# A change to a kernel

A Trainium2 kernel in raw Bass. Each change is traced through the code before it is run; then its result is given, and at the end why.

## The inputs

From the reference program:

~~~python
kernel_name = 'mk_gnn_preln_d4_gnn_r32_5c0426'
~~~

The reference program's inputs, by name, type and shape:

~~~text
x: float32 [3125, 128]
src: int32 [100000]
dst: int32 [100000]
L0_gnn_W: float32 [128, 128]
L0_gnn_b: float32 [128]
L1_gnn_Ws: float32 [3, 128, 128]
L1_gnn_Wd: float32 [3, 128, 128]
L1_gnn_att_s: float32 [3, 4, 32]
L1_gnn_att_d: float32 [3, 4, 32]
L1_gnn_b: float32 [3, 128]
L2_gnn_M_w: float32 [128, 256]
L2_gnn_M_b: float32 [128]
L2_gnn_U_w: float32 [128, 1664]
L2_gnn_U_b: float32 [128]
L2_gnn_bn_gamma: float32 [128]
L2_gnn_bn_beta: float32 [128]
L3_gnn_W1_neigh: float32 [128, 128]
L3_gnn_W1_root: float32 [128, 128]
L3_gnn_b1: float32 [128]
L3_gnn_W2_neigh: float32 [128, 128]
L3_gnn_W2_root: float32 [128, 128]
L3_gnn_b2: float32 [128]
~~~

## The kernel

This version passes the check below. Parts that the changes do not touch are left out, as marked.

~~~python
from contextlib import ExitStack
import concourse.bass as bass
from concourse import mybir
ALU = mybir.AluOpType
ACT = mybir.ActivationFunctionType
F32 = mybir.dt.float32
BF16 = mybir.dt.bfloat16
F16 = mybir.dt.float16
I32 = mybir.dt.int32
P = 128
D = 128
H = 4
C = D // H
HC = C + 1
GATW = H * HC
BIG = 1.5e38
NEG_SLOPE, GAT_EPS = 0.2, 1e-16
LN_EPS, BN_EPS, STD_EPS, PNA_DELTA = 1e-5, 1e-5, 1e-30, 2.5
MEAN0, GAT, PNA, MEAN1, MEAN2 = "mean0", "gat", "pna", "mean1", "mean2"
KINDS = [MEAN0, GAT, GAT, GAT, PNA, MEAN1, MEAN2]
GAT_FIRST, PNA_PASS, OUT_PASS = 1, 4, 6
NORMED = [0, 1, 4, 5]
SLOTS = 4
BT = 5
ROWS_SLOTS = 2
class Pass:
    def __init__(self, number, kind, lane, before):
        self.number, self.kind = number, kind
        self.steps = 7 if kind == PNA else 14
        self.by_pe = {GAT: 1, PNA: 0}.get(kind, 2)
        self.hots = 5 if kind == GAT else 25
        self.by_dma = self.steps - self.by_pe
        self.groups = lane // self.steps
        self.rounds = self.groups // SLOTS
        self.table_w = H * HC + 2 * H if kind == GAT else D
        self.step_w = {PNA: 3 * D, GAT: self.table_w}.get(kind, D)
        self.gather_at = D if kind == PNA else 0
        self.state_w = {PNA: 4 * D, GAT: GATW + H}.get(kind, D)
        self.ops = 1 if kind in (MEAN0, MEAN1, MEAN2) else 2
        self.updates = self.groups * self.steps * self.ops
        b = before
        self.gathers0 = b.gathers0 + b.rounds * b.by_dma * 16 if b else 0
        self.groups0 = b.groups0 + b.groups if b else 0
        self.steps0 = (b.steps0 + b.updates if b else 0) + 1
        self.rows0 = b.rows0 + b.groups // ROWS_SLOTS * 16 if b else 0
        self.pe_groups0 = b.pe_groups0 + (b.groups if b.by_pe else 0) if b else 0
        self.src_bc0 = b.src_bc0 + (b.groups // 2 * 16 if b.by_pe else 0) if b else 0
        self.hots0_gat = b.hots0_gat + (b.groups * b.hots if b.kind == GAT else 0) if b else 0
        self.hots0 = b.hots0 + (b.groups * b.hots if b.by_pe else 0) if b else 0
        self.splits0 = b.splits0 + (5 if b.by_pe else 0) if b else 0
        self.small0 = b.small0 + (12 * b.groups if b.kind == GAT else 0) if b else 0
        self.exps0 = b.exps0 + (b.groups if b.kind == GAT else 0) if b else 0
    def gathered(self, rnd):
        return self.gathers0 + self.by_dma * 16 + rnd * (self.by_dma * 16)
    def updated(self, rnd, s):
        n = self.steps * self.ops
        return rnd * (SLOTS * n) + (self.steps0 + (s + 1) * n)
def build(nc, x, src, dst, W0, b0, Ws, Wd, att_s, att_d, gat_b, M_w, M_b, U_w, U_b, gamma, beta,
          W1n, W1r, b1, W2n, W2r, b2, out):
    N, E = x.shape[0], src.shape[0]
    NT = 25
    NP = N // NT
    NN = P * NT
    NB = NT // BT
    MID = N // 2
    LANE = 784
    EP = P * LANE
    LAST_LANE = E - (P - 1) * LANE
    HI = NN // P
    assert N == NP * NT and NP <= P and 0 < LAST_LANE <= LANE and LANE % (14 * SLOTS) == 0
    passes = []
    for n, kind in enumerate(KINDS):
        passes.append(Pass(n, kind, LANE, passes[-1] if passes else None))
    GMAX = max(SLOTS * p.steps * p.step_w for p in passes)
    RMAX = max(ROWS_SLOTS * p.steps * p.state_w for p in passes)
    TW = max(p.table_w for p in passes)
    with ExitStack() as ctx:
        def sb(name, shape, dt=F32):
            return ctx.enter_context(nc.sbuf_tensor(name, shape, dt))
        def ps(name, shape):
            return ctx.enter_context(nc.psum_tensor(name, shape, F32))
        def sem(name):
            return ctx.enter_context(nc.semaphore(name))
        table_d = {w: nc.dram_tensor(f"table{w}", (NN, w), F32).ap() for w in {p.table_w for p in passes}}
        rows_d = {w: nc.dram_tensor(f"rows{w}", (EP, w), F32).ap() for w in {p.state_w for p in passes}}
        start_ad_d = nc.dram_tensor("start_ad", (EP + NN, H), F32).ap()
        pe_src_d = nc.dram_tensor("pe_src_d", (2 * LANE // 14 * P,), F16).ap()
        degree_d = nc.dram_tensor("degree", (NN,), F32).ap()
        start_d = nc.dram_tensor("start", (NN,), F32).ap()
        last_d = nc.dram_tensor("last", (NN,), F32).ap()
        xt = sb("xt", [P, NT, D])
        hT = sb("hT", [P, NT, P])
        root = sb("root", [P, NT, D])
        ring = sb("ring", [P, GMAX + RMAX])
        side = sb("side", [P, max(LANE * H, NT * (GATW + H))])
        pick = sb("pick", [P, NN])
        src_i = sb("src_i", [P, LANE], I32)
        dst_i = sb("dst_i", [P, LANE], I32)
        keep = sb("keep", [P, 2, LANE])
        fresh = sb("fresh", [P, LANE])
        src_win = sb("src_win", [P, SLOTS, 14], I32)
        keep_win = sb("keep_win", [P, SLOTS, 2, 14])
        iota_lo = sb("iota_lo", [P, P])
        zeros_b = sb("zeros_b", [P, P], BF16)
        ident = sb("ident", [P, P])
        ones = sb("ones", [P, P])
        before = sb("before", [P, P])
        lane_last = sb("lane_last", [P, 2])
        node_id = sb("node_id", [P, NT])
        same = sb("same", [P, 2, P])
        dfirst_i = sb("dfirst_i", [P, 1], I32)
        hist = sb("hist", [HI, P])
        deg = sb("deg", [P, NT])
        tmp = sb("tmp", [P, 4, NT])
        start = sb("start_s", [P, NT])
# ... lines 116 to 118 left out
        hrec = sb("hrec", [P, NT])
        cbias = sb("cbias", [P, NT])
        amp = sb("amp", [P, NT])
        att = sb("att", [P, NT])
        end_i = sb("end_i", [P, NT], I32)
        start_i = sb("start_i", [P, NT], I32)
        stats = sb("stats", [P, NT, 6])
        mv = sb("mv", [P, NT, 2])
        rstd = sb("rstd", [P, NT])
        wT = sb("wT", [P, 16, D])
        w_att = sb("w_att", [P, 3, GATW + H])
        w_sage = sb("w_sage", [P, 2, 2 * D])
        rowb = sb("rowb", [P, 10, D])
        B0, BG, BM, BU, BGAM, BBET, B1, B2 = 0, 1, 4, 5, 6, 7, 8, 9
        eps = sb("eps", [P, 2])
        e_b = sb("e_b", [P, 14, H])
        m_b = sb("m_b", [P, 15, H])
        d_b = sb("d_b", [P, 2, 14, H])
        cw_b = sb("cw_b", [P, 2, 14, H])
        ad_first = sb("ad_first", [P, TW])
        lane_x = sb("lane_x", [P, 4, P])
        lane_s = sb("lane_s", [P, 4, P])
        lane_e = sb("lane_e", [P, 2, P])
        Z = sb("Z", [P, 4 * D])
        sm = sb("sm", [P, 3, NT, 2 * H])
        rden = sb("rden", [P, NT, H])
        bn = sb("bn", [P, 3, D])
        table_s = sb("table_s", [P, NT, 3, TW], BF16)
        src_bc = sb("src_bc", [P, 2, 2 * P], F16)
        node_c = sb("node_c", [P, NT])
        psT = [ps(f"psT{i}", [P, 512]) for i in range(2)]
        psY = [ps(f"psY{i}", [P, 512]) for i in range(2)]
        psL = ps("psL", [P, 512])
        psZ = ps("psZ", [P, 512])
# ... lines 153 to 165 left out
        def gathered_rows(p, s):
            n = p.steps * p.step_w
            return ring[:, s * n:(s + 1) * n].rearrange("p (k w) -> p k w", w=p.step_w)
        def state_rows(p, r):
            n = p.steps * p.state_w
            return ring[:, GMAX + r * n:GMAX + (r + 1) * n].rearrange("p (k w) -> p k w", w=p.state_w)
        def ytab(p):
            return ring[:, 0:NT * p.table_w].rearrange("p (t w) -> p t w", w=p.table_w)
        u = ring[:, NT * TW:NT * (TW + D)].rearrange("p (t w) -> p t w", w=D)
        bc_start = ring[:, 3400:3400 + NN]
        bc_last = ring[:, 3400 + NN:3400 + 2 * NN]
        assert 3400 + 2 * NN <= GMAX
        aggT = ring[:, NT * 4 * D:NT * 4 * D + 8 * P].rearrange("p (a w) -> p a w", a=2)
        rest = ring[:, NT * (TW + D):NT * (2 * TW + D)].rearrange("p (t w) -> p t w", w=TW)
        assert NT * (2 * TW + D) <= GMAX and NT * 4 * D + 8 * P <= GMAX + RMAX
        def ends(p):
            return ring[:, 0:NT * p.state_w].rearrange("p (t w) -> p t w", w=p.state_w)
        def pick_t(t):
            return pick[:].rearrange("q (p t) -> q t p", t=NT)[:, t, :]
        ad_lane = side[:, 0:LANE * H].rearrange("p (j h) -> p j h", h=H)
        crossed = side[:, 0:NT * (GATW + H)].rearrange("p (t w) -> p t w", w=GATW + H)
        hbn = side[:, 0:NT * D].rearrange("p (t w) -> p t w", w=D)
        cleared = sem("cleared")
        src_in, dst_in, x_in = sem("src_in"), sem("dst_in"), sem("x_in")
        w_in = sem("w_in")
        zero_in = sem("zero_in")
        const_rdy = sem("const_rdy")
        const_step = sem("const_step")
        wT_ps, wT_rdy = sem("wT_ps"), sem("wT_rdy")
        dl_ps = sem("dl_ps")
        dve_chain = sem("dve_chain")
# ... lines 197 to 215 left out
        updated = sem("updated")
        small = sem("small")
# ... lines 218 to 256 left out
        def _(sp):
            sp.wait_ge(cleared, 1)
            sp.dma_start(dst_i[0:P - 1, :], dst[0:(P - 1) * LANE].rearrange("(p j) -> p j", j=LANE)).then_inc(dst_in, 16)
            sp.dma_start(dst_i[P - 1:P, 0:LAST_LANE],
                         dst[(P - 1) * LANE:E].rearrange("(a j) -> a j", a=1)).then_inc(dst_in, 16)
            sp.wait_ge(cleared, 2)
            sp.dma_start(src_i[0:P - 1, :], src[0:(P - 1) * LANE].rearrange("(p j) -> p j", j=LANE)).then_inc(src_in, 16)
            sp.dma_start(src_i[P - 1:P, 0:LAST_LANE],
                         src[(P - 1) * LANE:E].rearrange("(a j) -> a j", a=1)).then_inc(src_in, 16)
            sp.wait_ge(cleared, 3)
            sp.dma_start(xt[0:NP, :, :], x.rearrange("(p t) d -> p t d", t=NT)).then_inc(x_in, 16)
            for to, frm in loads:
                sp.dma_start(to, frm).then_inc(w_in, 16)
            sp.wait_ge(cleared, 4)
            sp.dma_start(start_ad_d[0:EP, :].rearrange("(p j) h -> p (j h)", p=P),
                         side[:, 0:LANE * H]).then_inc(zero_in, 16)
            sp.wait_ge(pe_src_rdy, 1)
            sp.dma_start(pe_src_d.rearrange("(k p) -> k p", p=P), pe_src).then_inc(pe_src_out, 16)
            sp.wait_ge(pe_src_out, 16)
            for p in passes:
# ... lines 277 to 280 left out
                if p.kind == GAT:
                    sp.wait_ge(ad_scattered, 16 * NT * (p.number - GAT_FIRST + 1))
                    sp.dma_start(ad_lane, start_ad_d[0:EP, :].rearrange("(p j) h -> p j h", p=P)).then_inc(ad_in, 16)
                lanes = rows_d[p.state_w].rearrange("(p j) w -> p j w", j=LANE)
                def broadcast(rnd, s):
                    n = p.by_pe * P
                    sp.dma_start(src_bc[:, s % 2, 0:n], pe_src_d[bass.ds(
                        rnd * (SLOTS * 2 * P) + (s * 2 * P + 2 * P - n), n)].partition_broadcast(P)).then_inc(src_bc_in[s % 2], 16)
# ... lines 289 to 293 left out
                def store(rnd, final=False):
                    for s in range(SLOTS):
                        if p.by_pe and not (final and s >= SLOTS - 2):
                            sp.wait_ge(is_src_rdy, rnd * (p.hots * SLOTS) + (p.hots0 + p.hots * (s + 1)))
                            broadcast(rnd, s + 2)
                        sp.wait_ge(updated, p.updated(rnd, s))
                        sp.dma_start(lanes[:, bass.ds(rnd * (SLOTS * p.steps) + s * p.steps, p.steps), :],
                                     state_rows(p, s % ROWS_SLOTS)).then_inc(rows_out[s % ROWS_SLOTS], 16)
# ... lines 302 to 322 left out
            for r in range(ROWS_SLOTS):
                sp.wait_ge(rows_out[r], passes[-1].rows0 + passes[-1].groups // ROWS_SLOTS * 16)
        @block.gpsimd
        def _(pool):
# ... lines 327 to 339 left out
            for p in passes:
# ... lines 341 to 359 left out
                def gather(rnd):
                    for s in range(SLOTS):
# ... lines 362 to 364 left out
                        if type(rnd) is not int or rnd > 0:
                            pool.wait_ge(updated, p.updated(rnd - 1, s))
                            if type(rnd) is not int:
                                pool.sem_inc(gate, 1)
# ... lines 369 to 378 left out
                for r in range(ROWS_SLOTS):
                    pool.wait_ge(rows_out[r], p.rows0 + p.groups // ROWS_SLOTS * 16)
                pool.wait_ge(laneT_ps, p.number + 1)
                for t in range(NT):
# ... lines 383 to 386 left out
        def _(act):
            norm = 0
            act.wait_ge(src_in, 32)
            act.wait_ge(lanes_rdy, 1)
            for p in passes:
                if p.number in NORMED:
                    norm += 1
                def deviation(b):
                    if p.number in NORMED and b < NB:
                        at = slice(BT * b, BT * (b + 1))
                        act.wait_ge(var_rdy, NB * (norm - 1) + b + 1)
                        nc.scalar.activation(rstd[:, at], mv[:, at, 1], ACT.Sqrt, bias=eps[:, 0:1]).then_inc(std_rdy, 1)
                deviation(0)
                deviation(1)
                for b in range(7):
                    k = min(4, NT - 4 * b)
                    act.wait_ge(hT_ps, 7 * p.number + b + 1)
                    nc.scalar.activation(hT[:, 4 * b:4 * b + k, :],
                                         psT[b % 2][:, 0:k * P].rearrange("f (t n) -> f t n", n=P),
                                         ACT.Relu).then_inc(hT_rdy, 1)
                    deviation(b + 2)
                for b in range(6 if p.by_pe else 0):
                    w = p.table_w
                    if b < 5:
                        act.wait_ge(y_rdy, 2 * NT * p.number + 10 * (b + 1))
                        nc.scalar.copy(table_s[:, 5 * b:5 * b + 5, 0, 0:w], ytab(p)[:, 5 * b:5 * b + 5, :]).then_inc(hi_rdy, 1)
                    if b >= 1:
                        act.wait_ge(rest_rdy, p.splits0 + b)
                        nc.scalar.copy(table_s[:, 5 * b - 5:5 * b, 1, 0:w], rest[:, 5 * b - 5:5 * b, 0:w]).then_inc(mid_rdy, 1)
                def window(rnd, s):
                    at = bass.ds(rnd * (SLOTS * p.steps) + s * p.steps, p.steps)
                    z = s % SLOTS
                    nc.scalar.copy(src_win[:, z, 0:p.steps], src_i[:, at]).then_inc(src_rdy, 1)
                    nc.scalar.copy(keep_win[:, z, :, 0:p.steps], keep[:, :, at]).then_inc(keep_rdy, 1)
                def fetch(rnd, s, final=False):
                    if not p.by_pe or final and s == SLOTS:
                        return
                    act.wait_ge(fetched, rnd * SLOTS + (p.pe_groups0 + s + 1))
                    z = s % SLOTS
                    if type(rnd) is not int or rnd > 0 or s >= SLOTS:
                        act.wait_ge(updated, p.updated(rnd - 1, s))
                    rows = gathered_rows(p, z)
                    for k in range(p.by_pe):
                        ins = nc.scalar.copy(rows[:, p.by_dma + k, p.gather_at:p.gather_at + p.table_w],
                                             psY[k][:, 0:p.table_w])
                    ins.then_inc(fetched_rdy, 1)
                def one_hots(rnd, s):
                    act.wait_ge(src_bc_in[s % 2], rnd * 32 + (p.src_bc0 + s // 2 * 16 + 16))
                    n = p.by_pe * P
                    for b in range(NB + 1):
                        if b < NB:
                            for t in range(BT * b, BT * (b + 1)):
                                ins = nc.scalar.activation(is_src[:, t, P:P + n], src_bc[:, s % 2, 0:n], ACT.Square,
                                                           bias=node_c[:, t:t + 1], scale=-1.0)
                            ins.then_inc(distant, 1)
                        if b:
                            act.wait_ge(distant, rnd * (NB * SLOTS) + (p.hots0_gat + NB * s + b))
                            at = slice(BT * (b - 1), BT * b)
                            nc.scalar.activation(is_src[:, at, 0:n], is_src[:, at, P:P + n], ACT.Relu,
                                                 bias=1.0, scale=-1.0).then_inc(is_src_rdy, 1)
                def group(rnd, s, final):
                    if not (final and s >= SLOTS - 2):
                        if type(rnd) is not int or rnd > 0 or s >= 2:
                            act.wait_ge(gathered[(s - 2) % SLOTS], p.gathered(rnd if s >= 2 else rnd - 1))
                            act.wait_ge(updated, p.updated(rnd, s - 2))
                        window(rnd, s + 2)
                    if p.kind == GAT:
                        act.wait_ge(small, rnd * (12 * SLOTS) + (p.small0 + 12 * s + 9))
                        nc.scalar.activation(cw_b[:], d_b[:], ACT.Exp).then_inc(exp_rdy, 1)
                        fetch(rnd, s + 1, final)
                        if not (final and s >= SLOTS - 2):
                            one_hots(rnd, s + 2)
                    elif p.kind == PNA:
                        rows = gathered_rows(p, s)
                        act.wait_ge(gathered[s], p.gathered(rnd))
                        nc.scalar.activation(rows[:, :, 0:D], rows[:, :, D:2 * D], ACT.Square).then_inc(sq_rdy, 1)
                        nc.scalar.mul(rows[:, :, 2 * D:3 * D], rows[:, :, D:2 * D], -1.0).then_inc(sq_rdy, 1)
                    else:
                        fetch(rnd, s + 1, final)
                if p.number:
                    act.wait_ge(updated, p.steps0 - 1)
                window(0, 0)
                window(0, 1)
                if p.by_pe:
                    act.wait_ge(split_rdy, p.splits0 + 5)
                    act.wait_ge(table_out, 16 * NB * (p.number + 1))
                    if p.kind == GAT:
                        one_hots(0, 0)
                        act.wait_ge(ad_scattered, 16 * NT * (p.number - GAT_FIRST + 1))
                    fetch(0, 0)
                    if p.kind == GAT:
# ... lines 478 to 485 left out
                if p.number == 0:
                    act.wait_ge(ln_in, 1)
                    nc.scalar.activation(amp[:], deg[:], ACT.Ln, bias=1.0).then_inc(ln_rdy, 1)
                if p.kind == GAT:
                    g = p.number - GAT_FIRST
                    act.wait_ge(laneE_in, g + 1)
                    nc.scalar.activation(lane_e[:], lane_e[:], ACT.Exp).then_inc(laneE_rdy, 1)
                    for b in range(NB):
                        at = slice(BT * b, BT * (b + 1))
                        act.wait_ge(ga_in, NB * g + b + 1)
                        nc.scalar.activation(sm[:, 1, at, :], sm[:, 1, at, :], ACT.Exp).then_inc(ga_rdy, 1)
                if p.kind == PNA:
                    for t in range(NT):
                        if t % BT == 0:
                            at = slice(t, t + BT)
                            act.wait_ge(sd_in, t // BT + 1)
                            nc.scalar.activation(ends(p)[:, at, 0:D], ends(p)[:, at, 0:D], ACT.Sqrt,
                                                 bias=eps[:, 1:2]).then_inc(sd_rdy, 1)
                        act.wait_ge(aggT_ps, t + 1)
                        if t >= 2:
                            act.wait_ge(pna_ps, t - 1)
                        nc.scalar.copy(aggT[:, t % 2, :], psT[t % 2][:]).then_inc(aggT_rdy, 1)
                    for b in range(NB):
                        at = slice(BT * b, BT * (b + 1))
                        act.wait_ge(bn_dev, b + 1)
                        nc.scalar.activation(root[:, at, :], hbn[:, at, :], ACT.Square).then_inc(bn_sq_in, 1)
                    act.wait_ge(bn_var, 1)
                    nc.scalar.activation(bn[:, 2, :], bn[:, 1, :], ACT.Sqrt, bias=eps[:, 0:1]).then_inc(bn_std, 1)
        @block.tensor
        def _(pe):
# ... lines 516 to 525 left out
            pe.wait_ge(pe_cols, 1)
            nc.tensor.transpose(psS[0:2 * LANE // 14, 0:P], lane_x[:, 0, 0:2 * LANE // 14], ident[:]).then_inc(pe_src_ps, 1)
            pe.wait_ge(wT_rdy, 4)
            for p in passes:
                g = p.number - GAT_FIRST
                for b in range(7):
                    if b >= 2:
                        pe.wait_ge(hT_rdy, 7 * p.number + b - 1)
                    pe.wait_ge(u_rdy, NB * p.number + min(4 * b + 3, NT - 1) // BT + 1)
                    for t in range(4 * b, min(4 * b + 4, NT)):
                        ins = nc.tensor.transpose(psT[b % 2][:, (t % 4) * P:(t % 4 + 1) * P], u[:, t, :], ident[:])
# ... lines 537 to 544 left out
                def fetch(rnd):
                    for s in range(SLOTS):
                        for k in range(p.by_pe):
                            if type(rnd) is not int or rnd > 0 or s > 0:
                                if k == 0:
                                    pe.wait_ge(fetched_rdy, rnd * SLOTS + (p.pe_groups0 + s))
                            for t in range(NT):
                                if k == 0:
                                    pe.wait_ge(is_src_rdy, rnd * (p.hots * SLOTS)
                                               + (p.hots0 + p.hots * s + t * p.hots // NT + 1))
                                for c in range(3):
                                    ins = nc.tensor.matmul(psY[k][:, 0:p.table_w], is_src[:, t, k * P:(k + 1) * P],
                                                           table_s[:, t, c, 0:p.table_w],
                                                           start=(t == 0 and c == 0), stop=(t == NT - 1 and c == 2))
                        ins.then_inc(fetched, 1)
                        if p.number == 0:
                            count(rnd, s)
# ... lines 562 to 568 left out
                    def count(rnd, s):
                        pe.wait_ge(onehot_rdy, rnd * (2 * SLOTS) + 2 * (s + 1))
                        for k in range(p.steps):
                            ins = nc.tensor.matmul(psH[0:HI, 0:P], onehot[:, s % 2, k, P:P + HI],
                                                   onehot[:, s % 2, k, 0:P], start=False, stop=False,
                                                   skip_group_check=True)
                        ins.then_inc(counted, 1)
# ... lines 576 to 591 left out
                else:
                    pe.wait_ge(updated, p.updated(p.rounds - 1, SLOTS - 1))
                for k in range(parts):
                    frm = lane_x[:, k, :] if p.kind == GAT else state_rows(p, 1)[:, p.steps - 1, k * D:(k + 1) * D]
# ... lines 596 to 609 left out
                    def node_sum(t):
                        pe.wait_ge(pna_rdy, t + 1)
                        return nc.tensor.matmul(psS[:, 0:D], ones[0:NP, :], hbn[0:NP, t, :], start=(t == 0), stop=(t == NT - 1))
# ... lines 613 to 642 left out
        def _(dve):
            v = nc.vector
            chain = [0]
            def link(ins):
                chain[0] += 1
                ins.then_inc(dve_chain, 1)
                dve.wait_ge(dve_chain, chain[0])
            def over_heads(a, n):
                return a.unsqueeze(len(a.shape)).broadcast_to(list(a.shape) + [n])
            def over_feats(a):
                return a.unsqueeze(2).broadcast_to([P, a.shape[1], D])
            def over_tiles(a, n):
                return a.unsqueeze(1).broadcast_to([P, n, D])
            def moments(b):
                for t in range(BT * b, BT * (b + 1)):
                    ins = v.bn_stats(stats[:, t, :], xt[:, t, :])
                link(ins)
                for t in range(BT * b, BT * (b + 1)):
                    ins = v.bn_aggr(mv[:, t, :], stats[:, t, :])
                ins.then_inc(var_rdy, 1)
            def normalize(norm, b):
                at = slice(BT * b, BT * (b + 1))
                dve.wait_ge(std_rdy, NB * norm + b + 1)
                link(v.reciprocal(rstd[:, at], rstd[:, at]))
                for t in range(BT * b, BT * (b + 1)):
                    ins = v.tensor_scalar(u[:, t, :], xt[:, t, :], mv[:, t, 0:1], rstd[:, t:t + 1],
                                          ALU.subtract, ALU.mult)
                ins.then_inc(u_rdy, 1)
            v.memset(dst_i[:], N).then_inc(cleared, 1)
            v.memset(src_i[:], 0).then_inc(cleared, 1)
            v.memset(xt[:], 0.0).then_inc(cleared, 1)
# ... lines 674 to 686 left out
            link(v.tensor_copy(lo_hi[:, 1, :], part_i))
            v.tensor_copy(dfirst_i[:], dst_i[:, 0:1]).then_inc(lanes_rdy, 1)
            dve.wait_ge(lanes_rdy, 1)
            v.tensor_copy(dlast[:, 0, :], dst_i[:, LANE - 1:LANE].broadcast_to([P, P])).then_inc(dl_rdy, 1)
            for b in range(4):
                dve.wait_ge(wT_ps, b + 1)
# ... lines 693 to 711 left out
            dve.wait_ge(pe_src_ps, 1)
            v.tensor_copy(pe_src, psS[0:2 * LANE // 14, 0:P]).then_inc(pe_src_rdy, 1)
            dve.wait_ge(x_in, 16)
            dve.wait_ge(zero_in, 16)
            for p in passes:
# ... lines 717 to 727 left out
                def split(b):
                    if p.by_pe and 1 <= b <= 5:
                        at = slice(5 * b - 5, 5 * b)
                        dve.wait_ge(hi_rdy, p.splits0 + b)
                        dve.wait_ge(y_rdy, 2 * NT * p.number + 10 * b)
                        v.tensor_tensor(rest[:, at, 0:w], y[:, at, :], table_s[:, at, 0, 0:w], ALU.subtract).then_inc(rest_rdy, 1)
                    if p.by_pe and b >= 2:
                        at = slice(5 * b - 10, 5 * b - 5)
                        dve.wait_ge(mid_rdy, p.splits0 + b - 1)
                        v.tensor_tensor(table_s[:, at, 2, 0:w], rest[:, at, 0:w], table_s[:, at, 1, 0:w],
                                        ALU.subtract).then_inc(split_rdy, 1)
                for t in range(NT):
                    dve.wait_ge(y_ps, NT * p.number + t + 1)
                    pt = psY[t % 2]
                    if p.kind == GAT:
                        v.tensor_copy(y[:, t, 0:GATW].rearrange("p (h c) -> p h c", h=H)[:, :, 0:C],
                                      pt[:, 0:D].rearrange("p (h c) -> p h c", h=H)).then_inc(y_rdy, 1)
                        v.tensor_copy(y[:, t, GATW:GATW + 2 * H], pt[:, D:D + 2 * H]).then_inc(y_rdy, 1)
                    elif p.kind == MEAN0:
                        v.tensor_copy(y[:, t, :], pt[:, 0:D]).then_inc(y_rdy, 1)
# ... lines 748 to 774 left out
                if p.number:
                    for r in range(ROWS_SLOTS):
                        dve.wait_ge(rows_out[r], p.rows0)
                dve.wait_ge(table_out, 16 * NB * (p.number + 1))
                v.memset(state_rows(p, 1)[:, p.steps - 1, :], 0.0).then_inc(updated, 1)
                def one_hots(rnd, s):
                    n = p.by_pe * P
                    if type(rnd) is not int or rnd > 0 or s > 0:
                        dve.wait_ge(fetched, rnd * SLOTS + (p.pe_groups0 + s))
                    dve.wait_ge(src_bc_in[s % 2], rnd * 32 + (p.src_bc0 + s // 2 * 16 + 16))
                    for t in range(NT):
                        v.tensor_scalar(is_src[:, t, 0:n], src_bc[:, s % 2, 0:n], node_c[:, t:t + 1], None,
                                        ALU.is_equal).then_inc(is_src_rdy, 1)
                if p.by_pe and p.kind != GAT:
                    one_hots(0, 0)
                def group(rnd, s, final=False):
                    rows, r = gathered_rows(p, s), s % ROWS_SLOTS
                    state = state_rows(p, r)
                    prev = [state_rows(p, 1 - r)[:, p.steps - 1, :]] + [state[:, k, :] for k in range(p.steps - 1)]
                    n0 = p.steps0 + s * p.steps * p.ops
                    at = rnd * (SLOTS * p.steps * p.ops)
                    if p.number == 0:
                        if type(rnd) is not int or rnd > 0 or s >= 2:
                            dve.wait_ge(counted, rnd * SLOTS + (s - 1))
                        for c, (a, n) in enumerate(((0, P), (P, HI))):
                            digit = lo_hi[:, c, bass.ds(rnd * (SLOTS * p.steps) + s * p.steps, p.steps)]
                            v.tensor_tensor(onehot[:, s % 2, :, a:a + n],
                                            iota_lo[:, 0:n].unsqueeze(1).broadcast_to([P, p.steps, n]),
                                            digit.unsqueeze(2).broadcast_to([P, p.steps, n]),
                                            ALU.is_equal).then_inc(onehot_rdy, 1)
                    if p.by_pe:
                        if p.kind != GAT and not (final and s == SLOTS - 1):
                            one_hots(rnd, s + 1)
                        dve.wait_ge(fetched_rdy, rnd * SLOTS + (p.pe_groups0 + s + 1))
                    dve.wait_ge(gathered[s], p.gathered(rnd))
                    dve.wait_ge(keep_rdy, rnd * SLOTS + (p.groups0 + s + 1))
                    kw = keep_win[:, s, :, :]
                    if p.kind == GAT:
                        s0 = p.small0 + 12 * s
                        sat = rnd * (12 * SLOTS)
                        def after(n):
                            dve.wait_ge(small, sat + (s0 + n))
                        edges = bass.ds(rnd * (SLOTS * p.steps) + s * p.steps, p.steps)
                        v.tensor_tensor(e_b[:], rows[:, :, GATW:GATW + H], ad_lane[:, edges, :], ALU.add).then_inc(small, 1)
                        after(1)
                        v.scalar_tensor_tensor(e_b[:], e_b[:], NEG_SLOPE, e_b[:], ALU.mult, ALU.max).then_inc(small, 1)
                        after(2)
                        for h in range(H):
                            v.tensor_tensor_scan(m_b[:, 1:15, h], kw[:, 1, :], e_b[:, :, h], m_b[:, 0, h:h + 1],
                                                 ALU.min, ALU.max).then_inc(small, 1)
                        after(6)
                        v.tensor_tensor(d_b[:, 0, :, :], m_b[:, 0:14, :], over_heads(kw[:, 1, :], H), ALU.min).then_inc(small, 1)
                        after(7)
                        v.tensor_tensor(d_b[:, 0, :, :], d_b[:, 0, :, :], m_b[:, 1:15, :], ALU.subtract).then_inc(small, 1)
                        v.tensor_tensor(d_b[:, 1, :, :], e_b[:], m_b[:, 1:15, :], ALU.subtract).then_inc(small, 1)
                    if type(rnd) is not int or rnd > 0 or s >= ROWS_SLOTS:
                        dve.wait_ge(rows_out[r], rnd * (SLOTS // ROWS_SLOTS * 16) + (p.rows0 + s // ROWS_SLOTS * 16))
                    if p.kind == GAT:
                        v.tensor_copy(state[:, :, GATW:GATW + H], m_b[:, 1:15, :]).then_inc(small, 1)
                        v.tensor_copy(m_b[:, 0, :], m_b[:, 14, :]).then_inc(small, 1)
                        dve.wait_ge(exp_rdy, rnd * SLOTS + (p.exps0 + s + 1))
                        for_heads = rows[:, :, 0:GATW].rearrange("p k (h c) -> p k h c", h=H)
                        v.tensor_tensor(for_heads, for_heads, over_heads(cw_b[:, 1, :, :], HC), ALU.mult).then_inc(small, 1)
                        after(12)
                        for k in range(p.steps):
                            dve.wait_ge(updated, at + (n0 + 2 * k))
                            v.tensor_tensor(state[:, k, 0:GATW].rearrange("p (h c) -> p h c", h=H),
                                            prev[k][:, 0:GATW].rearrange("p (h c) -> p h c", h=H),
                                            over_heads(cw_b[:, 0, k, :], HC), ALU.mult).then_inc(updated, 1)
                            dve.wait_ge(updated, at + (n0 + 2 * k + 1))
                            v.tensor_tensor(state[:, k, 0:GATW], state[:, k, 0:GATW], rows[:, k, 0:GATW],
                                            ALU.add).then_inc(updated, 1)
                    elif p.kind == PNA:
                        dve.wait_ge(sq_rdy, rnd * (2 * SLOTS) + 2 * (s + 1))
                        for k in range(p.steps):
                            dve.wait_ge(updated, at + (n0 + 2 * k - (1 if s or k or type(rnd) is not int or rnd else 0)))
                            v.scalar_tensor_tensor(state[:, k, 0:2 * D], prev[k][:, 0:2 * D], kw[:, 0, k:k + 1],
                                                   rows[:, k, 0:2 * D], ALU.mult, ALU.add).then_inc(updated, 1)
                            dve.wait_ge(updated, at + (n0 + 2 * k))
                            v.scalar_tensor_tensor(state[:, k, 2 * D:4 * D], prev[k][:, 2 * D:4 * D], kw[:, 1, k:k + 1],
                                                   rows[:, k, D:3 * D], ALU.min, ALU.max).then_inc(updated, 1)
                    else:
                        for k in range(p.steps):
                            dve.wait_ge(updated, at + (n0 + k))
                            v.scalar_tensor_tensor(state[:, k, :], prev[k], kw[:, 0, k:k + 1], rows[:, k, :],
                                                   ALU.mult, ALU.add).then_inc(updated, 1)
                for s in range(SLOTS):
                    group(0, s)
# ... lines 863 to 865 left out
                for s in range(SLOTS):
                    group(p.rounds - 1, s, final=True)
                dve.wait_ge(updated, p.updated(p.rounds - 1, SLOTS - 1))
                if p.number == 0:
                    dve.wait_ge(counted, p.groups + 1)
                    v.tensor_copy(hist[:], psH[0:HI, 0:P]).then_inc(hist_rdy, 1)
                    dve.wait_ge(deg_in, 16)
# ... lines 873 to 876 left out
                    link(v.tensor_scalar(last[:], tmp[:, 0, :], psS[:, 0:1], None, ALU.add))
                    v.tensor_tensor(start[:], last[:], deg[:], ALU.subtract).then_inc(seg_rdy, 1)
                    dve.wait_ge(seg_rdy, 1)
                    v.tensor_scalar(last[:], last[:], -1.0, None, ALU.add).then_inc(seg_rdy, 1)
# ... lines 881 to 905 left out
                if p.kind == GAT:
# ... lines 907 to 916 left out
                    link(v.tensor_tensor(lane_e[:, 0, :], lane_e[:, 0, :], lane_s[:, 2, :], ALU.subtract))
                    v.tensor_tensor(lane_e[:, 1, :], mx, lane_s[:, 2, :], ALU.subtract).then_inc(laneE_in, 1)
                    dve.wait_ge(laneE_rdy, g + 1)
                    link(v.tensor_tensor(lane_x[:, 0, :], num, lane_e[:, 1, :], ALU.mult))
# ... lines 921 to 927 left out
                    link(v.tensor_copy(z[:, :, C:HC], heads[1][:, :, 0:1]))
                    v.tensor_copy(Z[:, GATW:GATW + H], heads[2][:, :, 0]).then_inc(Z_rdy, 1)
                else:
                    dve.wait_ge(laneT_ps, p.number + 1)
# ... lines 932 to 939 left out
                def node_states(b):
                    dve.wait_ge(ends_in[b], 16 * BT * (p.number + 1))
                    for t in range(BT * b, BT * (b + 1)):
# ... lines 943 to 946 left out
                        elif p.kind == PNA:
                            v.tensor_tensor(en[:, t, 0:2 * D], pt[:, 0:2 * D], en[:, t, 0:2 * D], ALU.add)
                            v.scalar_tensor_tensor(en[:, t, 2 * D:4 * D], pt[:, 2 * D:4 * D], cbias[:, t:t + 1],
                                                   en[:, t, 2 * D:4 * D], ALU.add, ALU.max).then_inc(node_rdy, 1)
                        else:
                            v.tensor_tensor(en[:, t, :], pt[:, 0:D], en[:, t, :], ALU.add).then_inc(node_rdy, 1)
                    dve.wait_ge(node_rdy, NT * p.number + BT * (b + 1))
                    if p.kind == GAT:
# ... lines 955 to 959 left out
                        v.tensor_tensor(sm[:, 1, at, H:2 * H], sm[:, 0, at, 0:H], sm[:, 0, at, H:2 * H],
                                        ALU.subtract).then_inc(ga_in, 1)
                def layer_out(b):
                    at = slice(BT * b, BT * (b + 1))
# ... lines 964 to 1043 left out
_INS = ["x", "src", "dst", "L0_gnn_W", "L0_gnn_b", "L1_gnn_Ws", "L1_gnn_Wd", "L1_gnn_att_s", "L1_gnn_att_d", "L1_gnn_b",
        "L2_gnn_M_w", "L2_gnn_M_b", "L2_gnn_U_w", "L2_gnn_U_b", "L2_gnn_bn_gamma", "L2_gnn_bn_beta",
        "L3_gnn_W1_neigh", "L3_gnn_W1_root", "L3_gnn_b1", "L3_gnn_W2_neigh", "L3_gnn_W2_root", "L3_gnn_b2"]
def kernel(**inputs):
# ... lines 1048 to 1053 left out
    for name in _INS:
        a = _np.ascontiguousarray(inputs[name])
        arrays[f"in_{name}_dram"] = a
        args.append(nc.dram_tensor(f"in_{name}_dram", a.shape, _mybir.dt.from_np(a.dtype), kind="ExternalInput").ap())
    x = inputs["x"]
    args.append(nc.dram_tensor("out_0_dram", tuple(x.shape), _mybir.dt.float32, kind="ExternalOutput").ap())
# ... lines 1060 to 1063 left out
~~~

## The check

Each version is built for the chip and then run in the instruction-level simulator with its race detector on. The run must end, and the outputs must be finite and agree with the reference within bounds. A version can fail by a data race, a semaphore race, a deadlock, NaN or inf, wrong values, a read of memory that it has not written, or a refusal by the build. The simulator fills memory that was never written with NaN and refuses most reads of bytes that still belong to an earlier tile. The race detector takes semaphore waits and drains, with what follows from them, as order. Queue order serves between TensorE's matmuls and transposes, except in the row-tile case below; on another engine it does not order a compute instruction's write after an earlier compute instruction's read, whatever the distance. It also counts as data races, when nothing orders them, two engines on one PSUM bank and 32-partition quadrant, reads included; two matmuls from different row tiles of one tiling mode into one bank and quadrant; and two Pool instructions in which different Q7 cores both read or both write the same 16 partitions, the cores being counted from each operand's start partition. A wait on an engine's compute instruction covers its earlier compute instructions. Most reads of SBUF or PSUM bytes last written under another tensor's name are refused, padding included.

## Change 1, to the kernel above

~~~diff
--- before.py
+++ after.py
@@ -22,6 +22,7 @@
 NORMED = [0, 1, 4, 5]
 SLOTS = 4
 BT = 5
+GAT_SMALL = 19
 ROWS_SLOTS = 2
 class Pass:
     def __init__(self, number, kind, lane, before):
@@ -36,8 +37,8 @@
         self.step_w = {PNA: 3 * D, GAT: self.table_w}.get(kind, D)
         self.gather_at = D if kind == PNA else 0
         self.state_w = {PNA: 4 * D, GAT: GATW + H}.get(kind, D)
-        self.ops = 1 if kind in (MEAN0, MEAN1, MEAN2) else 2
-        self.updates = self.groups * self.steps * self.ops
+        self.group_updates = {GAT: self.steps + 1, PNA: 2 * self.steps}.get(kind, self.steps)
+        self.updates = self.groups * self.group_updates
         b = before
         self.gathers0 = b.gathers0 + b.rounds * b.by_dma * 16 if b else 0
         self.groups0 = b.groups0 + b.groups if b else 0
@@ -48,12 +49,12 @@
         self.hots0_gat = b.hots0_gat + (b.groups * b.hots if b.kind == GAT else 0) if b else 0
         self.hots0 = b.hots0 + (b.groups * b.hots if b.by_pe else 0) if b else 0
         self.splits0 = b.splits0 + (5 if b.by_pe else 0) if b else 0
-        self.small0 = b.small0 + (12 * b.groups if b.kind == GAT else 0) if b else 0
+        self.small0 = b.small0 + (GAT_SMALL * b.groups if b.kind == GAT else 0) if b else 0
         self.exps0 = b.exps0 + (b.groups if b.kind == GAT else 0) if b else 0
     def gathered(self, rnd):
         return self.gathers0 + self.by_dma * 16 + rnd * (self.by_dma * 16)
     def updated(self, rnd, s):
-        n = self.steps * self.ops
+        n = self.group_updates
         return rnd * (SLOTS * n) + (self.steps0 + (s + 1) * n)
 def build(nc, x, src, dst, W0, b0, Ws, Wd, att_s, att_d, gat_b, M_w, M_b, U_w, U_b, gamma, beta,
           W1n, W1r, b1, W2n, W2r, b2, out):
@@ -96,8 +97,9 @@
         pick = sb("pick", [P, NN])
         src_i = sb("src_i", [P, LANE], I32)
         dst_i = sb("dst_i", [P, LANE], I32)
-        keep = sb("keep", [P, 2, LANE])
-        fresh = sb("fresh", [P, LANE])
+        keep_all = sb("keep", [P, 2, LANE + 1])
+        keep = keep_all[:, :, 0:LANE]
+        fresh = sb("fresh", [P, LANE], BF16)
         src_win = sb("src_win", [P, SLOTS, 14], I32)
         keep_win = sb("keep_win", [P, SLOTS, 2, 14])
         iota_lo = sb("iota_lo", [P, P])
@@ -131,10 +133,13 @@
         rowb = sb("rowb", [P, 10, D])
         B0, BG, BM, BU, BGAM, BBET, B1, B2 = 0, 1, 4, 5, 6, 7, 8, 9
         eps = sb("eps", [P, 2])
-        e_b = sb("e_b", [P, 14, H])
+        span8 = sb("span8", [P, LANE], BF16)
+        e_b = sb("e_b", [P, 15, H])
+        top_b = sb("top_b", [P, 14, H])
+        far_b = sb("far_b", [P, 14, H])
         m_b = sb("m_b", [P, 15, H])
-        d_b = sb("d_b", [P, 2, 14, H])
-        cw_b = sb("cw_b", [P, 2, 14, H])
+        d_b = sb("d_b", [P, 15, H])
+        cw_b = sb("cw_b", [P, 15, H])
         ad_first = sb("ad_first", [P, TW])
         lane_x = sb("lane_x", [P, 4, P])
         lane_s = sb("lane_s", [P, 4, P])
@@ -178,6 +183,8 @@
         aggT = ring[:, NT * 4 * D:NT * 4 * D + 8 * P].rearrange("p (a w) -> p a w", a=2)
         rest = ring[:, NT * (TW + D):NT * (2 * TW + D)].rearrange("p (t w) -> p t w", w=TW)
         assert NT * (2 * TW + D) <= GMAX and NT * 4 * D + 8 * P <= GMAX + RMAX
+        spans = [keep_all[:, 1, 1:LANE + 1], dst_i[:].bitcast(BF16)[:, 0:LANE],
+                 dst_i[:].bitcast(BF16)[:, LANE:2 * LANE], span8[:]]
         def ends(p):
             return ring[:, 0:NT * p.state_w].rearrange("p (t w) -> p t w", w=p.state_w)
         def pick_t(t):
@@ -451,7 +458,7 @@
                             act.wait_ge(updated, p.updated(rnd, s - 2))
                         window(rnd, s + 2)
                     if p.kind == GAT:
-                        act.wait_ge(small, rnd * (12 * SLOTS) + (p.small0 + 12 * s + 9))
+                        act.wait_ge(small, rnd * (GAT_SMALL * SLOTS) + (p.small0 + GAT_SMALL * s + 16))
                         nc.scalar.activation(cw_b[:], d_b[:], ACT.Exp).then_inc(exp_rdy, 1)
                         fetch(rnd, s + 1, final)
                         if not (final and s >= SLOTS - 2):
@@ -787,12 +794,20 @@
                                         ALU.is_equal).then_inc(is_src_rdy, 1)
                 if p.by_pe and p.kind != GAT:
                     one_hots(0, 0)
+                if p.number == 0:
+                    link(v.memset(e_b[:, 14, :], -BIG))
+                    link(v.memset(keep_all[:, 1, LANE:LANE + 1], -BIG))
+                    for i in range(1, 4):
+                        n = 2 ** (i - 1)
+                        link(v.memset(spans[i][:, LANE - n:LANE], -BIG))
+                        link(v.tensor_tensor(spans[i][:, 0:LANE - n], spans[i - 1][:, 0:LANE - n],
+                                             spans[i - 1][:, n:LANE], ALU.min))
                 def group(rnd, s, final=False):
                     rows, r = gathered_rows(p, s), s % ROWS_SLOTS
                     state = state_rows(p, r)
                     prev = [state_rows(p, 1 - r)[:, p.steps - 1, :]] + [state[:, k, :] for k in range(p.steps - 1)]
-                    n0 = p.steps0 + s * p.steps * p.ops
-                    at = rnd * (SLOTS * p.steps * p.ops)
+                    n0 = p.steps0 + s * p.group_updates
+                    at = rnd * (SLOTS * p.group_updates)
                     if p.number == 0:
                         if type(rnd) is not int or rnd > 0 or s >= 2:
                             dve.wait_ge(counted, rnd * SLOTS + (s - 1))
@@ -810,40 +825,55 @@
                     dve.wait_ge(keep_rdy, rnd * SLOTS + (p.groups0 + s + 1))
                     kw = keep_win[:, s, :, :]
                     if p.kind == GAT:
-                        s0 = p.small0 + 12 * s
-                        sat = rnd * (12 * SLOTS)
+                        s0 = p.small0 + GAT_SMALL * s
+                        sat = rnd * (GAT_SMALL * SLOTS)
                         def after(n):
                             dve.wait_ge(small, sat + (s0 + n))
                         edges = bass.ds(rnd * (SLOTS * p.steps) + s * p.steps, p.steps)
-                        v.tensor_tensor(e_b[:], rows[:, :, GATW:GATW + H], ad_lane[:, edges, :], ALU.add).then_inc(small, 1)
+                        e = e_b[:, 0:p.steps, :]
+                        v.tensor_tensor(e, rows[:, :, GATW:GATW + H], ad_lane[:, edges, :], ALU.add).then_inc(small, 1)
                         after(1)
-                        v.scalar_tensor_tensor(e_b[:], e_b[:], NEG_SLOPE, e_b[:], ALU.mult, ALU.max).then_inc(small, 1)
-                        after(2)
+                        v.scalar_tensor_tensor(e, e, NEG_SLOPE, e, ALU.mult, ALU.max).then_inc(small, 1)
+                        frm = e_b
+                        for i in range(4):
+                            far = 2 ** i
+                            n = p.steps + 1 - far if i == 0 else p.steps - far
+                            linked = spans[i][:, bass.ds(rnd * (SLOTS * p.steps) + s * p.steps, n)]
+                            after(2 + 2 * i)
+                            v.tensor_tensor(far_b[:, 0:n, :], frm[:, far:far + n, :], over_heads(linked, H),
+                                            ALU.min).then_inc(small, 1)
+                            after(3 + 2 * i)
+                            v.tensor_tensor(top_b[:, 0:n, :], frm[:, 0:n, :], far_b[:, 0:n, :], ALU.max).then_inc(small, 1)
+                            frm = top_b
+                        after(10)
                         for h in range(H):
-                            v.tensor_tensor_scan(m_b[:, 1:15, h], kw[:, 1, :], e_b[:, :, h], m_b[:, 0, h:h + 1],
+                            v.tensor_tensor_scan(m_b[:, 1:15, h], kw[:, 1, :], top_b[:, :, h], m_b[:, 0, h:h + 1],
                                                  ALU.min, ALU.max).then_inc(small, 1)
-                        after(6)
-                        v.tensor_tensor(d_b[:, 0, :, :], m_b[:, 0:14, :], over_heads(kw[:, 1, :], H), ALU.min).then_inc(small, 1)
-                        after(7)
-                        v.tensor_tensor(d_b[:, 0, :, :], d_b[:, 0, :, :], m_b[:, 1:15, :], ALU.subtract).then_inc(small, 1)
-                        v.tensor_tensor(d_b[:, 1, :, :], e_b[:], m_b[:, 1:15, :], ALU.subtract).then_inc(small, 1)
+                        after(14)
+                        v.scalar_tensor_tensor(d_b[:, 0, :], m_b[:, 0, :], kw[:, 1, 0:1], m_b[:, 1, :],
+                                               ALU.min, ALU.subtract).then_inc(small, 1)
+                        v.tensor_tensor(d_b[:, 1:15, :], e, m_b[:, 1:15, :], ALU.subtract).then_inc(small, 1)
                     if type(rnd) is not int or rnd > 0 or s >= ROWS_SLOTS:
                         dve.wait_ge(rows_out[r], rnd * (SLOTS // ROWS_SLOTS * 16) + (p.rows0 + s // ROWS_SLOTS * 16))
                     if p.kind == GAT:
                         v.tensor_copy(state[:, :, GATW:GATW + H], m_b[:, 1:15, :]).then_inc(small, 1)
+                        after(15)
                         v.tensor_copy(m_b[:, 0, :], m_b[:, 14, :]).then_inc(small, 1)
                         dve.wait_ge(exp_rdy, rnd * SLOTS + (p.exps0 + s + 1))
                         for_heads = rows[:, :, 0:GATW].rearrange("p k (h c) -> p k h c", h=H)
-                        v.tensor_tensor(for_heads, for_heads, over_heads(cw_b[:, 1, :, :], HC), ALU.mult).then_inc(small, 1)
-                        after(12)
-                        for k in range(p.steps):
-                            dve.wait_ge(updated, at + (n0 + 2 * k))
-                            v.tensor_tensor(state[:, k, 0:GATW].rearrange("p (h c) -> p h c", h=H),
-                                            prev[k][:, 0:GATW].rearrange("p (h c) -> p h c", h=H),
-                                            over_heads(cw_b[:, 0, k, :], HC), ALU.mult).then_inc(updated, 1)
-                            dve.wait_ge(updated, at + (n0 + 2 * k + 1))
-                            v.tensor_tensor(state[:, k, 0:GATW], state[:, k, 0:GATW], rows[:, k, 0:GATW],
-                                            ALU.add).then_inc(updated, 1)
+                        v.tensor_tensor(for_heads, for_heads, over_heads(cw_b[:, 1:15, :], HC), ALU.mult).then_inc(small, 1)
+                        after(GAT_SMALL)
+                        dve.wait_ge(updated, at + n0)
+                        v.tensor_tensor(state[:, 0, 0:GATW].rearrange("p (h c) -> p h c", h=H),
+                                        prev[0][:, 0:GATW].rearrange("p (h c) -> p h c", h=H),
+                                        over_heads(cw_b[:, 0, :], HC), ALU.mult).then_inc(updated, 1)
+                        dve.wait_ge(updated, at + (n0 + 1))
+                        v.tensor_tensor(state[:, 0, 0:GATW], state[:, 0, 0:GATW], rows[:, 0, 0:GATW],
+                                        ALU.add).then_inc(updated, 1)
+                        for k in range(1, p.steps):
+                            dve.wait_ge(updated, at + (n0 + k + 1))
+                            v.scalar_tensor_tensor(state[:, k, 0:GATW], prev[k][:, 0:GATW], kw[:, 0, k:k + 1],
+                                                   rows[:, k, 0:GATW], ALU.mult, ALU.add).then_inc(updated, 1)
                     elif p.kind == PNA:
                         dve.wait_ge(sq_rdy, rnd * (2 * SLOTS) + 2 * (s + 1))
                         for k in range(p.steps):
~~~

### Trace

1. The diff, hunk by hunk.
- `GAT_SMALL = 19`: `small` increments per GAT group.
- `group_updates` replaces `steps * ops`: GAT 15, PNA 14, mean 14; feeds `updates`, `steps0`, `updated()`.
- `small0` uses `GAT_SMALL`.
- `keep_all` is [P, 2, 785], `keep` a view of it; `fresh` becomes BF16.
- New `span8` (BF16), `top_b`, `far_b`; `e_b`, `d_b`, `cw_b` become [P, 15, H].
- `spans`: `keep_all[:, 1, 1:785]`, two BF16 halves of `dst_i`, and `span8`.
- ScalarE waits for `small` at offset 16 before the Exp.
- Pass 0 on VectorE: memsets and three `min` ops build `spans[1..3]`, each under `link` (`dve_chain`).
- `n0`, `at` use `group_updates`.
- GAT group: a four-trip loop over `far_b`/`top_b`, a scan over `top_b`, new `d_b` rows, `after(15)`, and 15 updates.

2. Do the `small` counts add up to 19? The add is 1, the leaky max 2, the loop 3 to 10, the four scans 11 to 14, the `d_b[:, 0, :]` op 15, the `d_b[:, 1:15, :]` op 16, the state copy 17, the `m_b[:, 0, :]` copy 18, the `for_heads` multiply 19. The total equals `GAT_SMALL`. ScalarE waits for 16, covering both `d_b` writes. In pass 1, `small0` = 0: group (0,0) waits for 16, group (0,3) for 73, and the last, (13,3), for 988 + 57 + 16 = 1061 out of 56 × 19 = 1064. Every threshold is reachable.

3. Do the `updated` counts agree? A GAT group increments twice for step 0 and 13 times for k = 1..13: 15. Step 1 waits for `n0 + 2`, the add; step 13 waits for `n0 + 14`, step 12's result. `updated(rnd, s)` = `steps0 + (s+1)*15 + rnd*60` is the count after the group. PNA 2 × 7 = 14 and mean 14 keep their old values. The counts close.

4. Trip i = 0: far = 1, n = 14. The min reads `e_b[:, 1:15]` after `after(2)`; row 14 comes from the pass-0 memset to -BIG, which is linked. It writes `far_b[0:14]` as increment 3. After `after(3)` the max writes all 14 rows of `top_b` as 4. The previous group's scans read `top_b`, and its `after(14)` completed them; its `far_b` reads ended by `after(10)`. `e` is rewritten after the previous `after(19)`. These are ordered.

5. Trips 1 to 3. For i = 1: far = 2, n = 12, `after(4)`, reads `top_b[2:14]`, `after(5)`, in-place max on rows 0:12. For i = 2: n = 10, `after(6)`, `after(7)`. For i = 3: far = 8, n = 6, `after(8)`, `after(9)`, reads `top_b[8:14]`. Each write to `far_b` follows a wait on the max that last read it, and each write to `top_b` follows a wait on the min that read it. `linked` for the last group starts at 770: i = 0 covers `spans[0]` 770..783, which is `keep_all` columns 771..784, with 784 memset; i = 3 covers 770..775. All slices lie within 784.

6. Is the write of `m_b[:, 0, :]` ordered after its readers? The readers are the scans (11 to 14) and op 15. `after(15)` stands directly before the copy. The next group's scans write `m_b[:, 1:15]` after this group's `after(19)`, which covers readers 15, 16, 17 and 18. The `d_b` write of the next group follows `wait_ge(exp_rdy, ...)` of this group, so the Exp has finished reading. The next Exp writes `cw_b` after `small` 16 of the next group; op 15 there is issued after waits on `updated` up to `n0 + 14`, which cover the step-0 multiply that reads `cw_b[:, 0, :]`. No gap is left here.

7. Is the arithmetic the same? `keep[1]` acts as +BIG for a continuing segment and -BIG at a new one, as the scan's `min`/`max` use implies. `spans[0][j]` = `keep[1][j+1]` links j to j+1; `spans[1][j]` = min of two such links j to j+2; `spans[2]` links j to j+4, `spans[3]` j to j+8, tails at -BIG. After four trips `top_b[j]` is the maximum of `e` from j to the end of its segment inside the group, reach 15 against 13 needed. Row 13 with a link to the next group takes min(-BIG, link) = -BIG, so it stays `e[13]`. The scan then gives each segment one constant maximum from its first row, including the carry `m_b[0]`. The old factor exp(min(m[k-1], keep) - m[k]) is therefore 1 inside a segment and 0 at a start for k ≥ 1, which is `kw[:, 0, k]` as the mean branch uses it. Step 0 keeps the exp factor. The state at a segment's last row and the stored maximum there match the old ones. BF16 rounding of 1.5e38 stays finite and still dwarfs `e`. A difference -BIG - m fed to Exp occurred before too.

8. Does overwriting `dst_i` in pass 0 race with a reader? Printed readers are the `dfirst_i` copy, covered by `wait_ge(lanes_rdy, 1)`, and the `dlast` copy, which has no direct wait. The Trainium skill says under "VectorE: DVE Perf Modes" that same-engine order without a semaphore is unsafe, so a wait is needed. Later VectorE waits supply it: `wait_ge(pe_src_ps, 1)` rests on `pe_cols`, and before the span block VectorE waits on `table_out`, while `link(v.memset(e_b...))` waits on a later VectorE instruction, which covers all earlier ones. No printed line reads the old contents of `dst_i` on another engine or in a later pass; the setup lines and `gather` are partly left out. The bitcast views keep the tensor's name, and 2 × 784 BF16 equals 784 × 4 bytes.

9. Neighbours of the span block. ScalarE `window` reads `keep` columns 0..783 while VectorE writes column 784 of row 1: disjoint bytes. The last span op is linked before `group(0, 0)`. The memset and min of one trip write disjoint columns. The `link` calls sit outside any dynamic loop, so `chain[0]` stays exact.

10. Operands and space. A min with fp32 inputs and a BF16 SBUF output, and a min of fp32 with a broadcast BF16 input, are SBUF operands starting at partition 0 at element-aligned offsets (second half at byte 1568). The fp32 pointer scalar `kw[:, 1, 0:1]` is [P, 1]. SBUF: `fresh` -1568, `span8` +1568, `keep` +8, `e_b` +16, `top_b` and `far_b` +448, `d_b` and `cw_b` -416: +56 bytes. The uses of `fresh` are left out, as are dynamic-slice register demands in the loop: four more `bass.ds` operands.

11. Weighing. Semaphore counts, waits, bounds and values hold on every printed line. The riskiest new access is the overwrite of `dst_i` by the spans, closed for VectorE readers by `link(v.memset(e_b[:, 14, :], -BIG))`. Residual risk lies in unprinted readers of `dst_i` or `fresh` and in builder checks on the BF16 operands. The version should pass.

Verdict before the run: it passes the check (chance of passing: 66 in 100).

### Result

The version passed the check.

## Why change 1 passed

A near version failed with a data race:

~~~text
RaceCondition: Single-core race (core 0)
WRITE(m_b) without proper synchronization with prior op READ(m_b) which is DVE instruction #2717, but this WRITE is only synchronized with DVE instructions through #2716.
Prior Instruction I-17978 : DVE TensorScalarPtr wait:S[small]>=14 out=[dt.float32@d_b_set:[[60, 128], [1, 4]]] in=[dt.float32@m_b_set:[[60, 128], [1, 4]], dt.float32@keep_win_set+14:[[112, 128], [1, 1]], dt.float32@m_b_set+4:[[60, 128], [1, 4]]] op0=AluOpType.min reverse0=False op1=AluOpType.subtract reverse1=False apply_transpose=False is_tensor_scalar_addr=False is_scalar_tensor_tensor=True is_tensor_tensor_scan=False negate_second_output=False  update:S[small]++1
[cut]
~~~

From that version to this one:

~~~diff
--- before.py
+++ after.py
@@ -858,4 +858,5 @@
                     if p.kind == GAT:
                         v.tensor_copy(state[:, :, GATW:GATW + H], m_b[:, 1:15, :]).then_inc(small, 1)
+                        after(15)
                         v.tensor_copy(m_b[:, 0, :], m_b[:, 14, :]).then_inc(small, 1)
                         dve.wait_ge(exp_rdy, rnd * SLOTS + (p.exps0 + s + 1))
~~~

The tightest place is the carry of the running maximum, `v.tensor_copy(m_b[:, 0, :], m_b[:, 14, :])`. The change adds a new reader of that row: `v.scalar_tensor_tensor(d_b[:, 0, :], m_b[:, 0, :], kw[:, 1, 0:1], m_b[:, 1, :], ALU.min, ALU.subtract)`, increment 15 of `small` (add 1, leaky max 2, loop 3 to 10, scans 11 to 14). `after(14)` covers only the scans. `after(15)`, directly before the copy, orders the write after that read.

The near version lacks this line. Its message names that reader: `wait:S[small]>=14`, min then subtract, `m_b` and `m_b+4` in, 4 elements of `d_b` out, DVE instruction #2717, with the write synchronized only through #2716. The write is cut from the message, but #2716 is the last scan (increment 14), and this copy is the only write of `m_b` between `after(15)` and `after(GAT_SMALL)`. The `rows_out[r]` wait between them is skipped for the first two groups and covers only an earlier store.

The rule is the check's: outside TensorE, queue order does not order a compute instruction's write after an earlier compute instruction's read. In the original, row 0 was read by increment 7, and `after(7)` protected the same copy. The Trainium skill, "VectorE: DVE Perf Modes", measures stale reads after writes on one engine, not this write-after-read case; the chip was not run.

The trace in hindsight. The forecast was right. Step 6 decided it: it listed the readers of `m_b[:, 0, :]` and closed them with `after(15)`, the line the near version lacks. Step 8 cited the skill too widely: the page measures a read after a write on one engine, while the overwrite of `dst_i` is a write after a read, for which the need of a wait comes from the check's rule. Step 11 named the `dst_i` overwrite as riskiest; it and step 8 rested on left-out setup lines and `gather`. Step 7 inferred the values of `keep` from its use; step 10 left the users of `fresh` and the register demand open. The pass settles these for the build and the simulator: no race on `dst_i`, BF16 operands accepted, values within bounds.

To carry over. When a change renumbers a VectorE chain counted on one semaphore, list the readers of each row that is overwritten later in the chain, and check that a wait before the write reaches the last reader's increment.
